# A change to a kernel

A Trainium2 kernel in raw Bass. Each change is traced through the code before it is run; then its result is given, and at the end why.

## The inputs

From the reference program:

~~~python
kernel_name = 'mk_xattn_ffn_d1_seqx_r4_8e1ab7'
~~~

The reference program's inputs, by name, type and shape:

~~~text
x: float32 [64, 256, 256]
ctx_1024: float32 [64, 120, 256]
L0_xattn_Wq: float32 [256, 256]
L0_xattn_bq: float32 [256]
L0_xattn_Wk: float32 [256, 256]
L0_xattn_bk: float32 [256]
L0_xattn_Wv: float32 [256, 256]
L0_xattn_bv: float32 [256]
L0_xattn_ln_gamma: float32 [256]
L0_xattn_ln_beta: float32 [256]
L0_ffn_gate_w: float32 [16, 256]
L0_ffn_expert_w: float32 [16, 256, 256]
L0_ffn_expert_b: float32 [16, 256]
~~~

## The kernel

This version passes the check below. Parts that the changes do not touch are left out, as marked.

~~~python
from contextlib import ExitStack
import concourse.bass as bass
from concourse import mybir
F32 = mybir.dt.float32
F32R = mybir.dt.float32r
BF16 = mybir.dt.bfloat16
I32 = mybir.dt.int32
U32 = mybir.dt.uint32
ALU = mybir.AluOpType
ACT = mybir.ActivationFunctionType
AX_X = mybir.AxisListType.X
P = 128
NB, S, D = 64, 256, 256
SC = 120
NH = 16
E = 16
NT = S // P
KC = D // P
TOK = NB * S
SCALE = (D // NH) ** -0.5
EPS = 1e-5
W0_COL, W1_COL, S_COL, ID_COL, POS_COL, RANK_COL, E0_COL, E1_COL = range(D, D + 8)
ROW = D + 8
FULL = D + ROW
BINS = E // 2
REGION = TOK + P
MIDDLES = BINS * REGION
TILES = TOK // P + BINS
# ... lines 29 to 37 stand in the diff
WHOLE_PAIRS = TOK // P // 2
TRIPS = (WHOLE_PAIRS + BINS) // PAIRS
MIXED = PAIRS - BINS
WARM_START, WARM_ATTEND, WARM_H2, WARM_GATE, WARM_TABLE, WARM_LOADS, WARM_BOUNDARY, WARM_ROWS = 12, 7, 4, 6, 17, 18, 36, 4
# ... lines 42 to 78 left out
def pair_number(k, i, j):
    return i * PAIRS + (k * TRIPS * PAIRS + j)
def mixed_pair(i, j):
    return isinstance(i, int) and i == TRIPS - 1 and MIXED <= j < PAIRS
def rows_loaded(k, i, j):
    n = j % PAIRS
    each_pass = 32 * TRIPS - 16 * (n >= MIXED)
    return i * 32 + (32 * (j // PAIRS) + 32 - 16 * mixed_pair(i, j) + k * each_pass - 16 * (k + 1) * (n == 0))
def put_count(k, i, j):
    n = j % PAIRS
    each_pass = 32 * TRIPS - 16 * (n >= MIXED - 1)
    return i * 32 + (32 * (j // PAIRS) + k * each_pass)
def first_trip(i):
    return isinstance(i, int) and i == 0
def table_reader(nc, eng, table, column, max_val):
    regs = [eng.alloc_register(f"column{column}_{n}") for n in range(V)]
    def read(k, i):
        count = min(P - i * V, V) if isinstance(i, int) else V
        row = column * 2 + k
        eng.load(regs[0:count], table[row:row + 1, bass.ds(i * V, count)])
        return [nc.snap(r, min_val=0, max_val=max_val[k]) for r in regs[0:count]]
# ... lines 100 to 106 stand in the diff
            return ctx.enter_context(nc.sbuf_tensor(name, shape, dt))
        def ps(name, shape, dt=F32):
            return ctx.enter_context(nc.psum_tensor(name, shape, dt))
        def sem(name):
            return ctx.enter_context(nc.semaphore(name))
        ident = sb("ident", [P, P])
# ... lines 113 to 115 left out
        before = sb("before", [P, P], BF16)
        not_before = sb("not_before", [P, P], BF16)
        head_mask = sb("head_mask", [P, KC, P])
# ... lines 119 to 125 stand in the diff
        eps = sb("eps", [P, 1])
        wq = sb("wq", [P, KC, D])
        wg = sb("wg", [P, KC, E])
# ... lines 129 to 141 left out
        pad_facts = sb("pad_facts", [P, 2, E, ROW - D])
        y = sb("y", [P, V, D])
# ... lines 144 to 151 left out
        q_t = sb("q_t", [P, KC, NT, P])
# ... lines 153 to 155 left out
        rows = sb("rows", [P, 4, NT, ROW])
# ... lines 157 to 171 left out
        cnt_i = sb("cnt_i", [P, 2, E], I32)
        cnt_f = sb("cnt_f", [P, 2, E])
        tiles_i = sb("tiles_i", [P, 2, E], I32)
# ... lines 175 to 181 stand in the diff
        reached = sb("reached", [P, 2, E])
# ... lines 183 to 209 stand in the diff
        ps_mg = ps("ps_mg", [P, 512])
        ps_att = ps("ps_att", [P, NT, D])
        ps_h2t = ps("ps_h2t", [P, KC, NT, P])
        ps_rank = ps("ps_rank", [P, 512])
        ktv = ps_mg[:, 0:D]
        logits = ps_mg[:, D:D + NT * E].rearrange("p (t e) -> p t e", e=E)
        rank = ps_rank[:, 0:NT * 2 * E].rearrange("p (t c e) -> p t c e", t=NT, e=E)
        ps_rt = [ps_ht, ps_h2t] + [b[:].rearrange("p (t c n) -> p t c n", t=2, c=KC) for b in (ps_mg, ps_rank)]
        ps_y = [ps_att] + [b[:].rearrange("p (t d) -> p t d", t=2) for b in (ps_q[1], ps_kv, ps_q[0])]
        YB = len(ps_y)
# ... lines 220 to 246 left out
        s_init = sem("dram_fill_written")
        s_prefill = sem("second_bins_filled")
# ... lines 249 to 291 left out
        s_pick = sem("rank_picked")
        s_pos = sem("positions_ready")
        s_end = sem("rank_ends_ready")
# ... lines 295 to 300 stand in the diff
        s_prt0 = sem("first_row_tile_transposed")
        s_rhead0 = sem("first_row_tile_head_ready")
        s_rt0 = sem("first_row_tile_copied")
        s_py0 = sem("first_tile_multiplied")
        s_y0 = sem("first_tile_result_ready")
        s_loc0 = sem("first_second_position_step")
        s_sum0 = sem("first_tile_rows_summed")
        s_mixed = sem("mixed_tiles_found")
        s_weights = sem("mixed_weights_ready")
        s_mixed_loc = sem("mixed_second_position_step")
# ... lines 311 to 316 left out
        s_loc = sem("second_position_step")
        s_part = [sem(f"partial_sums_loaded{n}") for n in range(SPLIT_PAIRS)]
        s_sum2 = sem("pair_rows_summed")
        s_put = [sem(f"pair_rows_put{n}") for n in range(PAIRS)]
# ... lines 321 to 325 left out
        def piece(n):
            return slice(n * E * D // WE_PIECES, (n + 1) * E * D // WE_PIECES)
        def expert(e):
            return slice(e * D, (e + 1) * D)
        def group(g):
            return slice(g * GROUP * D, (g + 1) * GROUP * D)
        block = ctx.enter_context(nc.Block())
        @block.sync
        def _(sp):
            def load(b):
                n = b.buf(4)
                if b.c >= 4:
                    sp.wait_ge(s_xb, (b - 4).times(1, 1))
                    sp.wait_ge(s_h, (b - 4).times(1, 1))
                    sp.wait_ge(s_crest, (b - 4).times(1, 1))
                sp.dma_start(x_sb[:, n], batch_of(x_v, b)).then_inc(s_x[n], 16)
                sp.dma_start(c_sb[:, n], batch_of(ctx_t, b)).then_inc(s_c[n], 16)
            load(Batch(0))
            wkv_of = wkv_t.rearrange("(c p) n -> p c n", p=P)
            for c in range(KC):
                sp.dma_start(wkv[:, c, :], wkv_of[:, c, :]).then_inc(s_wkv[c], 16)
            sp.dma_start(wq[:], wq_t.rearrange("(c p) n -> p c n", p=P)).then_inc(s_wq, 16)
            load(Batch(1))
            sp.dma_start(bq_sb[:], bq).then_inc(s_wq, 16)
            sp.dma_start(kv_bias[:], bkv.partition_broadcast(SC)).then_inc(s_bkv, 16)
            sp.dma_start(beta_sb[:], beta.partition_broadcast(P)).then_inc(s_beta, 16)
            sp.dma_start(gamma_sb[:], gamma.partition_broadcast(P)).then_inc(s_gamma, 16)
            sp.dma_start(wg[:], gate_t.rearrange("(c p) n -> p c n", p=P)).then_inc(s_wg, 16)
            sp.dma_start(be_in[:], be.rearrange("(p n) -> p n", p=P)).then_inc(s_be_in, 16)
            load(Batch(2))
            load(Batch(3))
            sp.dma_start(slab_sum.rearrange("p m j -> p (m j)"), we_slabs[0]).then_inc(s_slab0, 16)
            def prepare_experts(step):
                if step == SUM_STEP + 1:
                    sp.wait_ge(s_less, 2)
                    sp.dma_start(be_dram.rearrange("(p m) -> p m", p=P), be_less[:, 1]).then_inc(s_ebd, 16)
                for n in pieces(step - 4, 1):
                    sp.dma_start(we[:, :, piece(n)],
                                 we_t.rearrange("(c p) n -> p c n", p=P)[:, :, piece(n)]
                                 ).then_inc(s_we[n // (WE_PIECES // 2)], 16)
                if step in (LEAD - 4, LEAD - 3):
                    q = step - (LEAD - 4)
                    spare = bins[0][SPARE + 4 * q * P:SPARE + 4 * (q + 1) * P, :].rearrange("(j p) d -> p j d", p=P)
                    sp.dma_start(spare[:, :, 0:D], zeros[:, 0:D].unsqueeze(1).to_broadcast([P, 4, D])
                                 ).then_inc(s_init, 16)
# ... lines 371 to 387 stand in the diff
                if nxt.exists():
                    load(nxt)
                if s.c < LEAD:
                    prepare_experts(s.c)
                if LEAD <= s.c < LEAD + FILLS:
                    fill_second(s.c - LEAD)
            dense_steps(step, 0, NB)
# ... lines 395 to 400 stand in the diff
            def mixed_rows(k):
                sp.wait_ge(s_mixed, 1)
                sp.load(mixed_regs, mixed_at[0:1, k, :])
                return [nc.snap(r, min_val=0, max_val=(ROWS - P, DUMP - P)[k]) for r in mixed_regs]
# ... lines 405 to 409 left out
            def load_first(k, i):
                firsts = rows_of(k, i)
                for j in range(PAIRS):
                    if not first_trip(i):
                        sp.wait_ge(s_put[j], put_count(k, i, j))
                    for t in range(1 if mixed_pair(i, j) else 2):
                        sp.dma_start(row_in[:, 2 * j + t, D:FULL], bins[k][bass.ds(firsts[2 * j + t], P), :]
                                     ).then_inc(s_in0 if first_trip(i) and j + t == 0 else s_in[j], 16)
            def load_second(k, i):
                firsts = rows_of(k, i)
                def load_part(j, low, high, landed):
                    for t in range(2 * j, 2 * j + (1 if mixed_pair(i, j) else 2)):
                        first = first_trip(i) and t == 0 and landed is s_in[0]
                        sp.dma_start(row_in[:, t, low:high], bins[k][bass.ds(firsts[t], P), low:high]
                                     ).then_inc(s_in0 if first else landed, 16)
                if first_trip(i):
                    for j in range(PAIRS):
                        sp.wait_ge(s_put[j], put_count(1, 0, j))
                    load_part(0, D, FULL, s_in[0])
                    for j in range(1, SPLIT_PAIRS):
                        load_part(j, D, FULL, s_in[j])
                        load_part(j - 1, 0, D, s_part[j - 1])
                    load_part(SPLIT_PAIRS - 1, 0, D, s_part[SPLIT_PAIRS - 1])
                    for j in range(SPLIT_PAIRS, PAIRS):
                        load_part(j, 0, FULL, s_in[j])
                else:
                    for j in range(PAIRS):
                        sp.wait_ge(s_sum2, pair_number(k, i, j) - PAIRS + 1)
                        load_part(j, 0, FULL, s_in[j])
            expert_bodies(sp, load_first, 0, peel_first=1, peel_last=1)
            expert_bodies(sp, load_second, 1, peel_first=1, peel_last=1)
            for j in range(PAIRS):
                sp.wait_ge(s_put[j], put_count(2, 0, j))
        @block.gpsimd
        def _(pool):
            steps = [0]
            def done(ins):
                steps[0] += 1
                ins.then_inc(s_step, 1)
                pool.wait_ge(s_step, steps[0])
            done(pool.memset(ident[:], 0.0))
            pool.affine_select(out=ident[:], in_=ident[:], compare_op=ALU.not_equal, fill=1.0, base=0,
                               pattern=[[-1, P]], channel_multiplier=1).then_inc(s_ident, 1)
# ... lines 453 to 455 left out
            done(pool.affine_select(out=before[:], in_=ones_bf[:], compare_op=ALU.is_gt, fill=0.0, base=0,
                                    pattern=[[1, P]], channel_multiplier=-1))
            done(pool.affine_select(out=not_before[:], in_=ones_bf[:], compare_op=ALU.is_ge, fill=0.0, base=0,
                                    pattern=[[-1, P]], channel_multiplier=1))
            def context_rest(b):
# ... lines 461 to 463 left out
                pool.tensor_tensor(c_rest[:, b.buf(2)], c_sb[:, b.buf(4)],
                                   c_head[:, b.buf(2)].bitcast(F32),
                                   ALU.subtract).then_inc(s_crest, 1)
# ... lines 467 to 470 left out
            done(pool.affine_select(out=mask, in_=mask, compare_op=ALU.is_ge, fill=0.0, base=0,
                                    pattern=[[0, KC], [-G, P // G], [0, G]], channel_multiplier=1))
            pool.affine_select(out=mask, in_=mask, compare_op=ALU.is_ge, fill=0.0, base=G - 1,
# ... lines 474 to 481 stand in the diff
            base = bin_base[:].rearrange("p t c (r o) -> p t c r o", o=2)
            for t in range(NT):
                done(pool.iota(base[:, t, 0, :, 0], [[-REGION, BINS]], base=1 - REGION, channel_multiplier=0,
                               allow_small_or_imprecise_dtypes=True))
# ... lines 486 to 496 stand in the diff
            done(pool.memset(rows[:, :, :, D:ROW], 0.0))
            ids = rows[:].bitcast(I32)[:, :, :, ID_COL]
            pool.iota(ids, [[S, 4], [1, NT]], base=0, channel_multiplier=NT).then_inc(s_const, 1)
            pool.wait_ge(s_beta, 16)
            def make_pads():
                pool.wait_ge(s_const, 1)
                done(pool.memset(zeros[:], 0.0))
                done(pool.memset(pad_facts[:], 0.0))
# ... lines 505 to 511 stand in the diff
                    pool.wait_ge(s_slab0, 16)
                else:
                    pool.wait_ge(s_slab, 16 * (n - 1))
                pool.dma_start(slab_sum.rearrange("p m j -> p (m j)"), we_slabs[n], accum_op=ALU.add
                               ).then_inc(s_slab, 16)
            def add_bias(g):
# ... lines 518 to 522 left out
                pool.dma_start(we[:, :, group(g)],
                               be_dram[group(g)].partition_broadcast(P).unsqueeze(1).to_broadcast([P, KC, GROUP * D]),
# ... lines 525 to 528 left out
            def step(s):
# ... lines 530 to 534 left out
                if s.exists():
                    n = s.buf(2)
                    pool.wait_ge(s_x[s.buf(4)], s.uses(4, 16))
                    pool.tensor_tensor(x_beta[:, n], x_sb[:, s.buf(4)],
                                       beta_sb[:].unsqueeze(1).to_broadcast([P, NT, D]),
# ... lines 540 to 543 left out
                if f.exists():
                    r = rows[:, f.buf(4)]
                    if f.c >= 4:
                        pool.wait_ge(s_row[f.buf(4)], (f - 4).uses(4, 32))
                        ids = r[:, :, ID_COL].bitcast(I32)
# ... lines 549 to 551 left out
                    if f.c < NB - 1:
                        pool.wait_ge(s_w0, f.times(1, 1))
                        pool.tensor_tensor(r[:, :, W1_COL], r[:, :, W0_COL], exps[:, :, E + 1], ALU.mult).then_inc(s_w1, 1)
# ... lines 555 to 559 left out
                    if f.c == 0:
                        pool.wait_ge(s_init, 32)
                    for t in range(NT):
                        pool.indirect_dma_start(
                            out=bins[0], in_=r[:, t, :],
                            out_offset=bass.IndirectOffsetOnAxis(
                                ap=r[:, t, POS_COL:POS_COL + 1].bitcast(I32), axis=0),
# ... lines 567 to 576 left out
            pool.wait_ge(s_prefill, 2 * 16 * FILLS)
            def put(k, i):
                for j in range(PAIRS):
                    first = first_trip(i) and j == 0
                    if not first:
                        pool.wait_ge(s_sum2, pair_number(k, i, j) + 1)
                        settle(pool, s_passed)
                    last = isinstance(i, int) and i == TRIPS - 1
                    for t in range(2 * j, 2 * j + (1 if last and j >= MIXED - 1 else 2)):
                        if first:
                            pool.wait_ge(s_sum2 if t else s_sum0, pair_number(k, i, j) + 1 if t else k + 1)
                            settle(pool, s_passed)
                        pool.indirect_dma_start(
                            out=bins[1] if k == 0 else out, in_=row_in[:, t, :] if k == 0 else y[:, t, :],
                            out_offset=bass.IndirectOffsetOnAxis(ap=put_at[:, t:t + 1], axis=0),
# ... lines 592 to 595 left out
        def _(pe):
# ... lines 597 to 599 left out
            def start_ranks():
                pe.wait_ge(s_const, 1)
                pe.matmul(ps_rank[:, 0:NT * 2 * E], ones_row[:], bin_base[0:1].rearrange("o t c e -> o (t c e)"),
# ... lines 603 to 619 left out
            def attend(b):
# ... lines 621 to 624 left out
                for t in range(NT):
                    for c in range(KC):
                        mm = pe.matmul(ps_att[:, t, c * P:(c + 1) * P], q_t[:, c, t, :], kvm[:, c, :],
                                       start=True, stop=True)
                mm.then_inc(s_patt, 1)
            def transpose_h(b):
# ... lines 631 to 635 left out
                for c in range(KC):
                    for t in range(NT):
                        mm = pe.transpose(ps_ht[:, c, t, :], h[:, b.buf(4), t, c * P:(c + 1) * P], ident[:])
# ... lines 639 to 658 left out
            def transpose_h2(b):
# ... lines 660 to 662 left out
                for c in range(KC):
                    for t in range(NT):
                        mm = pe.transpose(ps_h2t[:, c, t, :], rows[:, b.buf(4), t, c * P:(c + 1) * P], ident[:])
# ... lines 666 to 722 left out
                    gate(s - 2)
            dense_steps(step, 0, NB + 3)
            close_ranks(Batch(NB - 1)).then_inc(s_end, 1)
# ... lines 726 to 731 stand in the diff
                    at = D + c * P
                    mm = pe.transpose(bank[:, t, c, :],
                                      row_in[:, 2 * (j % PAIRS) + t, at:at + P], ident[:])
                return mm
            def transpose_rows(k, i, j):
                pe.wait_ge(s_in[j % PAIRS], rows_loaded(k, i, j))
# ... lines 738 to 744 left out
            def offsets(k, i):
                at = places(k, i)
                if isinstance(i, int) and i == TRIPS - 1:
                    pe.load(expert_regs, expert_at[:])
                    at = at + [nc.snap(r, min_val=0, max_val=(E - 1) * D) for r in expert_regs]
                return at
# ... lines 751 to 758 left out
            def products_tile(j, t, at, bank):
                return products_with(j, t, bass.ds(at[2 * j + t], D), bank[:, t, :])
            def products(k, i, j, at):
                pe.wait_ge(s_rt, pair_number(k, i, j) + 1)
                bank = ps_y[j % YB]
                if mixed_pair(i, j):
                    for o in range(2):
                        mm = products_with(j, 0, bass.ds(at[2 * j + o], D), bank[:, o, :])
                else:
                    products_tile(j, 0, at, bank)
                    mm = products_tile(j, 1, at, bank)
                mm.then_inc(s_py, 1)
            def first_pair(k, at, bank):
# ... lines 772 to 777 left out
                products_tile(0, 0, at, first_y[0]).then_inc(s_py0, 1)
                transpose_rows(k, 0, 1)
                pe.wait_ge(s_rt, pair_number(k, 0, 0) + 1)
                products_tile(0, 1, at, first_y[1]).then_inc(s_py, 1)
            def multiply(k, i):
                at = first_at if first_trip(i) else offsets(k, i)
                for j in range(PAIRS):
                    starting = first_trip(i) and j < 2
                    ending = isinstance(i, int) and i == TRIPS - 1 and j >= PAIRS - 2
                    if not starting and not ending:
                        transpose_rows(k, i, j + 2)
# ... lines 789 to 794 stand in the diff
                if k == 1:
                    keep_warm(ps_rank, WARM_BOUNDARY)
                first_at = offsets(k, 0)
                first_pair(k, first_at, (ps_q[0], ps_rank)[k])
                expert_bodies(pe, multiply, k, peel_first=1, peel_last=1)
        @block.scalar
        def _(act):
# ... lines 802 to 818 left out
            def copy_q(b, dc):
# ... lines 820 to 824 left out
                act.activation(q_t[:, dc, :, :].rearrange("p t n -> p (t n)"), ps_q[dc][:, 0:S], ACT.Identity,
# ... lines 826 to 903 left out
            def head_rows(k, i, j):
                number = pair_number(k, i, j)
                act.wait_ge(s_prt, number + 1)
                if not (isinstance(number, int) and number < RB):
                    act.wait_ge(s_py, number + 1 - RB)
                tiles = slice(0, 1 if mixed_pair(i, j) else 2)
                act.activation(row_head[:, j % RB, tiles], ps_rt[j % RB][:, tiles], ACT.Copy).then_inc(s_rhead, 1)
# ... lines 911 to 913 left out
            def weigh(k, i, j):
                act.wait_ge(s_py, pair_number(k, i, j) + 1)
                bank = ps_y[j % YB]
                if mixed_pair(i, j):
                    act.wait_ge(s_weights, k * BINS // 2 + (j - MIXED) // 2 + 1)
# ... lines 919 to 925 left out
            def first_pairs(k):
                number = pair_number(k, 0, 0)
                act.wait_ge(s_prt0, k + 1)
                if k == 1:
                    act.wait_ge(s_py, number + 1 - RB)
                act.activation(row_head[:, 0, 0], first_rt[0][:, 0], ACT.Copy).then_inc(s_rhead0, 1)
                act.wait_ge(s_prt, number + 1)
# ... lines 933 to 936 left out
                act.wait_ge(s_py, number + 1)
# ... lines 938 to 952 left out
        def _(dve):
# ... lines 954 to 958 left out
            def mean_shift(n, b):
                dve.wait_ge(s_rstd[n], b.times(1, 1))
                dve.scalar_tensor_tensor(out=nmr[:], in0=st[:, n, b.buf(2), :, 1], scalar=-1.0,
                                         in1=rstd[:, n, b.buf(2), :], op0=ALU.mult, op1=ALU.mult).then_inc(s_nmr[n], 1)
            def copy_scores(b):
# ... lines 964 to 966 left out
                dve.tensor_tensor(scores, logits, rstd[:, 2, b.buf(2), :].unsqueeze(2).to_broadcast([P, NT, E]),
                                  ALU.mult).then_inc(s_sc, 1)
# ... lines 969 to 972 left out
            def score_gaps(b):
                dve.wait_ge(s_top, b.times(1, 1))
                dve.tensor_tensor(gaps[:], scores_top[:, :, 0:E + 2], top[:, :, 0:1].to_broadcast([P, NT, E + 2]),
                                  ALU.subtract).then_inc(s_gap, 1)
# ... lines 977 to 987 left out
            def sum_exps(b):
                dve.wait_ge(s_exp, b.times(1, 1))
                dve.tensor_reduce(sums[:], exps[:, :, 0:E], AX_X, ALU.add).then_inc(s_sums, 1)
# ... lines 991 to 993 left out
            def first_weights(b):
                dve.wait_ge(s_inv, b.times(1, 1))
                dve.tensor_tensor(rows[:, b.buf(4), :, W0_COL], inverse[:], rstd[:, 2, b.buf(2), :],
                                  ALU.mult).then_inc(s_w0, 1)
            def second_weights(b):
                dve.wait_ge(s_w0, b.times(1, 1))
                r = rows[:, b.buf(4)]
                dve.tensor_tensor(r[:, :, W1_COL], r[:, :, W0_COL], exps[:, :, E + 1], ALU.mult).then_inc(s_w1, 1)
            def pick_ranks(b):
                dve.wait_ge(s_prk, b.times(1, 1))
                dve.tensor_tensor(picked[:], rank.rearrange("p t c e -> p (t c) e"),
                                  onehot[:, b.buf(2)].rearrange("p t c e -> p (t c) e"),
                                  ALU.mult).then_inc(s_pick, 1)
# ... lines 1007 to 1024 left out
            def mask_ktv(b):
# ... lines 1026 to 1028 left out
                dve.tensor_tensor(kvm[:].rearrange("p c n -> p (c n)"), ktv,
                                  head_mask[:].rearrange("p c n -> p (c n)"), ALU.mult).then_inc(s_m, 1)
# ... lines 1031 to 1037 left out
            def finish_x1(b):
# ... lines 1039 to 1043 left out
                for t in range(NT):
                    dve.scalar_tensor_tensor(out=x1[:, b.buf(2), t, :], in0=scaled[:, t, :],
                                             scalar=rstd[:, 1, b.buf(2), t:t + 1],
                                             in1=x_beta[:, b.buf(2), t, :], op0=ALU.mult,
                                             op1=ALU.add).then_inc(s_x1, 1)
            def centre_gate():
                dve.wait_ge(s_gsum, 1)
                dve.scalar_tensor_tensor(out=wg_centred[:], in0=ps_fold[:, 0:E].unsqueeze(1).to_broadcast([P, KC, E]),
                                         scalar=1.0 / D, in1=wg[:], op0=ALU.mult, op1=ALU.add).then_inc(s_gfold, 1)
            def bias_less_sums():
                dve.wait_ge(s_slab, 16 * (SLABS - 1))
                dve.wait_ge(s_be_in, 16)
                dve.tensor_reduce(w_sums[:], slab_sum, AX_X, ALU.add).then_inc(s_wsum, 1)
                dve.wait_ge(s_wsum, 1)
                dve.tensor_tensor(be_less[:, 0], be_in[:], w_sums[:], ALU.subtract).then_inc(s_less, 1)
                dve.wait_ge(s_less, 1)
                dve.tensor_scalar(be_less[:, 1], be_less[:, 0], 1.0 / D, None, ALU.mult).then_inc(s_less, 1)
            def step(s):
                p, b, f, nxt = s - 1, s - 2, s - 3, s + 1
                if s.c == 0:
                    for c in range(KC):
# ... lines 1065 to 1067 left out
                        dve.tensor_tensor(wkv_rest[:, c, :], wkv[:, c, :], wkv_head[:, c, :].bitcast(F32),
                                          ALU.subtract).then_inc(s_wkvr, 1)
# ... lines 1070 to 1125 left out
            def done(*ins):
                steps[0] += 1
                ins[-1].then_inc(s_tab, 1)
                dve.wait_ge(s_tab, steps[0])
# ... lines 1130 to 1132 left out
            sh = shift[:, 0, 0:E].rearrange("p (r o) -> p r o", o=2)
            ends = totals[:, 0].rearrange("p (r o) -> p r o", o=2)
            many, tp, first_runs, upto_pairs = [b.rearrange("p c (r o) -> p c r o", o=2)
# ... lines 1136 to 1138 left out
            done(dve.tensor_tensor(cnt_f[:], totals, base_less[:], ALU.subtract),
                 dve.tensor_tensor(cnt_i[:], totals, base_less[:], ALU.subtract))
            done(dve.tensor_scalar(tiles_i[:], cnt_i[:], bits, None, ALU.logical_shift_right))
            dve.tensor_scalar(first_runs[:, :, :, 0], ceilings[:, :, :, 0], -1.0, 0.0, ALU.add, ALU.max)
# ... lines 1143 to 1150 stand in the diff
            dve.tensor_scalar(first_runs[:, :, :, 1], left_i[:], -1.0, 0.0, ALU.add, ALU.max)
            done(dve.tensor_scalar(tp[:, :, :, 1], left_i[:], -1.0, 0.0, ALU.add, ALU.max))
            dve.tensor_scalar(sh[:, :, 0], ends[:, :, 0], -1.0, 1.0, ALU.mult, ALU.add)
            dve.scalar_tensor_tensor(out=sh[:, :, 1], in0=tp[:, 0, :, 1], scalar=-float(P), in1=ends[:, :, 1],
                                     op0=ALU.mult, op1=ALU.add)
# ... lines 1156 to 1160 left out
            done(dve.tensor_scalar(shift[:, 0, E:E + 1], upto[:, 0, E - 1:E], -float(P), float(SPARE), ALU.mult, ALU.add),
                 dve.tensor_tensor(before_e, upto, tiles_f[:], ALU.subtract))
            done(dve.scalar_tensor_tensor(out=shift[:, 0, 0:E], in0=before_e[:, 0], scalar=-float(P),
                                          in1=shift[:, 0, 0:E], op0=ALU.mult, op1=ALU.add),
# ... lines 1165 to 1175 stand in the diff
            before_pairs, upto_pairs = [b.rearrange("p c (r o) -> p c r o", o=2) for b in (before_e, upto)]
            gone = shift[:, 1, 0:E].rearrange("p (r o) -> p r o", o=2)[:, :, 0]
# ... lines 1178 to 1210 stand in the diff
                dve.tensor_tensor(here, iota_e[:].unsqueeze(1).to_broadcast([P, many, E]),
                                  facts[:, :, E1_COL:E1_COL + 1].to_broadcast([P, many, E]), ALU.is_equal).then_inc(done, 1)
                dve.wait_ge(done, at + 1)
                dve.tensor_tensor(worth, here, base1[:].unsqueeze(1).to_broadcast([P, many, E]),
                                  ALU.mult).then_inc(done, 1)
# ... lines 1216 to 1233 stand in the diff
                w = D + (W0_COL, W1_COL)[k]
                dve.tensor_tensor(mixed_weights[:, :, bins],
# ... lines 1236 to 1242 stand in the diff
                                                scalar=row_in[:, slot, D + S_COL:D + S_COL + 1],
                                                in1=bank[:, t, :], op0=ALU.subtract, op1=ALU.add)
            def place_pair(j):
                pair = slice(2 * j, 2 * j + 2)
                dve.tensor_copy(put_at[:, pair], row_in[:, pair, D + ID_COL].bitcast(I32))
            def sum_rows(k, i, j):
                number = pair_number(k, i, j)
                dve.wait_ge(s_y, number + 1)
                if mixed_pair(i, j):
# ... lines 1252 to 1255 left out
                    else:
                        dve.wait_ge(s_put[j], put_count(k, i, j))
                        dve.tensor_copy(put_at[:, slot:slot + 1], row_in[:, slot, D + ID_COL:D + ID_COL + 1].bitcast(I32))
# ... lines 1259 to 1261 left out
                    dve.wait_ge(s_half, k * BINS + j - MIXED + 1)
                    at = dve.tensor_tensor(total, bank[:, 1, :], total, ALU.add)
                elif k == 0:
                    sum_tile(j, 0, ps_y[j % YB])
                    at = sum_tile(j, 1, ps_y[j % YB])
                else:
                    if isinstance(number, int) and number < TRIPS * PAIRS + SPLIT_PAIRS:
                        dve.wait_ge(s_part[j], 32)
                    if not (isinstance(number, int) and number < (TRIPS + 1) * PAIRS):
                        dve.wait_ge(s_put[j % PAIRS], put_count(k, i, j))
                    out_of = ps_y[j % YB]
                    j = j % PAIRS
                    pair = slice(2 * j, 2 * j + 2)
                    place_pair(j)
                    at = dve.tensor_tensor(y[:, pair], out_of[:], row_in[:, pair, 0:D], ALU.add)
                at.then_inc(s_sum2, 1)
            def first_pairs(k):
                number = pair_number(k, 0, 0)
# ... lines 1280 to 1282 left out
                    return dve.tensor_tensor(y[:, t], first_y[t][:, t, :], row_in[:, t, 0:D], ALU.add)
                for t, (headed, rested, count) in enumerate(((s_rhead0, s_rt0, k + 1), (s_rhead, s_rt, number + 1))):
                    dve.wait_ge(headed, count)
# ... lines 1286 to 1292 stand in the diff
                dve.wait_ge(s_y0, k + 1)
                sum_one(0).then_inc(s_sum0, 1)
                rest_rows(k, 0, 1)
# ... lines 1296 to 1307 stand in the diff
                for j in range(4 if first_trip(i) else 0, PAIRS):
                    rest_rows(k, i, j)
# ... lines 1310 to 1316 stand in the diff
                for j in range(PAIRS - 2, PAIRS):
                    sum_rows(k, TRIPS - 1, j)
def kernel(**inputs):
# ... lines 1320 to 1324 left out
    arrays = {
        "x": c(g["x"].reshape(TOK, D)),
# ... lines 1327 to 1340 left out
    args = [nc.dram_tensor(f"in_{n}", a.shape, mybir.dt.from_np(a.dtype), kind="ExternalInput").ap()
            for n, a in arrays.items()]
    out = nc.dram_tensor("out_rows", (OUT_ROWS, D), F32, kind="ExternalOutput").ap()
    build(nc, *args, out)
    r = run_bass_kernel_spmd(nc, [{f"in_{n}": a for n, a in arrays.items()}], core_ids=[0])
    return r.results[0]["out_rows"][0:TOK].reshape(NB, S, D)
~~~

## The check

Each version is built for the chip and then run in the instruction-level simulator with its race detector on. The run must end, and the outputs must be finite and agree with the reference within bounds. A version can fail by a data race, a semaphore race, a deadlock, NaN or inf, wrong values, a read of memory that it has not written, or a refusal by the build. The simulator fills memory that was never written with NaN and refuses most reads of bytes that still belong to an earlier tile. The race detector takes semaphore waits and drains, with what follows from them, as order. Queue order serves between TensorE's matmuls and transposes, except in the row-tile case below; on another engine it does not order a compute instruction's write after an earlier compute instruction's read, whatever the distance. It also counts as data races, when nothing orders them, two engines on one PSUM bank and 32-partition quadrant, reads included; two matmuls from different row tiles of one tiling mode into one bank and quadrant; and two Pool instructions in which different Q7 cores both read or both write the same 16 partitions, the cores being counted from each operand's start partition. A wait on an engine's compute instruction covers its earlier compute instructions. Most reads of SBUF or PSUM bytes last written under another tensor's name are refused, padding included.

## Change 1, to the kernel above

~~~diff
--- before.py
+++ after.py
@@ -29,9 +29,10 @@
 SPARE = (BINS + 1) * REGION
 ROWS = SPARE + BINS * P
 PAD_ID = TOK
-OUT_ROWS = TOK + 2 * E * P
+OUT_ROWS = TOK + TILES * P
 DUMP = TILES * P
-LEAD, FILLS, FACTS = 12, 34, 8
+BUMP = DUMP + 2 * E * P
+LEAD, FILLS = 12, 34
 V = 24
 PAIRS = V // 2
 FILL = TILES // FILLS
@@ -100,7 +101,7 @@
     return read
 def build(nc, x, ctx_t, wkv_t, wq_t, gate_t, we_t, we_slabs, bkv, be, bq, gamma, beta, out):
     bins = [nc.dram_tensor("bins0", [ROWS, ROW], F32, kind="Internal").ap(),
-            nc.dram_tensor("bins1", [DUMP + 2 * E * P, FULL], F32, kind="Internal").ap()]
+            nc.dram_tensor("bins1", [BUMP + TILES * P, FULL], F32, kind="Internal").ap()]
     be_dram = nc.dram_tensor("be_dram", [E * D], F32, kind="Internal").ap()
     with ExitStack() as ctx:
         def sb(name, shape, dt=F32):
@@ -119,7 +120,6 @@
         iota_e = sb("iota_e", [P, E])
         id_step = sb("id_step", [P, NT], I32)
         tile_no = sb("tile_no", [P, 1])
-        dump_of = sb("dump_of", [P, BINS])
         bin_base = sb("bin_base", [P, NT, 2, E])
         base_less = sb("base_less", [P, 2, E])
         expert_at = sb("expert_at", [1, E], I32)
@@ -175,7 +175,6 @@
         tiles_f = sb("tiles_f", [P, 2, E])
         over = sb("over", [P, 2, BINS])
         left_i = sb("left_i", [P, 2, BINS], I32)
-        left_f = sb("left_f", [P, 2, BINS])
         scan = sb("scan", [P, 2, 2, E // 2 + E])
         shift = sb("shift", [P, 2, E + 1])
         delta = sb("delta", [P, 2, E])
@@ -183,27 +182,33 @@
         reached_d = sb("reached_d", [P, 2, E])
         found = sb("found", [P, 2, 2])
         table = sb("table", [4, P], I32)
-        early = sb("early", [P, BINS])
-        edges = sb("edges", [P, 2, 3, BINS])
-        behind = sb("behind", [P, 2, 3, BINS])
+        floor_step = sb("floor_step", [P, E])
+        reached_f = sb("reached_f", [P, E])
+        floor = sb("floor", [P, 1])
+        cut = sb("cut", [P, 2, BINS])
         masks = sb("masks", [P, 2, 2, BINS])
-        valid = sb("valid", [P, BINS])
         mixed_at = sb("mixed_at", [P, 2, BINS], I32)
         mixed_weights = sb("mixed_weights", [P, 2, BINS])
-        place_of = sb("place_of", [P, 2, 2])
         base1 = sb("base1", [P, E])
         marks = sb("marks", [P, 2, 4, E])
         base_of = sb("base_of", [P, 4])
+        there = sb("there", [P, 4])
+        own_bump = sb("own_bump", [P, TILES])
+        bump = sb("bump", [P, TILES])
+        slack = sb("slack", [P, 1])
+        last = sb("last", [P, BINS])
         row_in = sb("row_in", [P, V, FULL])
         row_flat = row_in[:].rearrange("p v r -> p (v r)")
         wkv = row_flat[:, 0:4 * D].rearrange("p (c n) -> p c n", c=KC)
         slab_sum = row_flat[:, 4 * D:8 * D].rearrange("p (m j) -> p m j", m=ROW_CHUNKS)
         we_minus = row_flat[:, 8 * D:8 * D + KC * GROUP * D].rearrange("p (c n) -> p c n", c=KC)
+        tile_facts = row_flat[:, 12 * D:12 * D + TILES * (ROW - D)].rearrange("p (n d) -> p n d", n=TILES)
         put_at = sb("put_at", [P, V], I32)
         row_head = sb("row_head", [P, RB, 2, KC, P], F32R)
         row_rest = sb("row_rest", [P, RB, 2, KC, P], F32R)
         wkv_head, wkv_rest = [b[:].rearrange("p b t c n -> p (b t c n)")[:, 0:KC * 2 * D]
                               .rearrange("p (c n) -> p c n", c=KC) for b in (row_head, row_rest)]
+        new_rows = q_t[:, 0, 0, :]
         ps_ht = ps("ps_ht", [P, KC, NT, P])
         ps_kv = ps("ps_kv", [P, 2 * D])
         ps_q = [ps(f"ps_q{n}", [P, 512]) for n in range(KC)]
@@ -295,6 +300,9 @@
         s_tab = sem("table_step")
         s_found = sem("table_columns_ready")
         s_tt = sem("table_transposed")
+        s_new = sem("new_rows_of_tiles_ready")
+        s_spread = sem("new_rows_spread")
+        s_bump = sem("repeated_rows_marked")
         s_table = sem("table_placed")
         s_in = [sem(f"row_pair_loaded{n}") for n in range(PAIRS)]
         s_in0 = sem("first_row_tile_loaded")
@@ -371,17 +379,15 @@
                     sp.dma_start(spare[:, :, D:ROW], pad_facts[:, 1, 4 * q:4 * q + 4, :]).then_inc(s_init, 16)
                 if step == 0:
                     sp.wait_ge(s_const, 2)
-                    ends = bins[0][0:MIDDLES, :].rearrange("(r n) d -> n r d", n=REGION)[REGION - P:REGION]
+                    ends = bins[0][REGION:REGION + MIDDLES, :].rearrange("(r n) d -> n r d", n=REGION)[0:P]
                     sp.dma_start(ends[:, :, 0:D], zeros[:, 0:D].unsqueeze(1).to_broadcast([P, BINS, D])
                                  ).then_inc(s_init, 16)
-                    sp.dma_start(ends[:, :, D:ROW], pad_facts[:, 0, 0:BINS, :]).then_inc(s_init, 16)
-            facts_of_all = pad_facts[:].rearrange("p a e d -> p (a e) d")
+                    sp.dma_start(ends[:, :, D:ROW], pad_facts[:, 0, BINS:2 * BINS, :]).then_inc(s_init, 16)
             def fill_second(n):
-                j = n % FACTS
                 rows1 = bins[1][n * FILL * P:(n + 1) * FILL * P, :].rearrange("(n p) d -> p n d", p=P)
                 sp.dma_start(rows1[:, :, 0:2 * D], zeros[:].unsqueeze(1).to_broadcast([P, FILL, 2 * D])
                              ).then_inc(s_prefill, 16)
-                sp.dma_start(rows1[:, :, 2 * D:FULL], facts_of_all[:, j * FILL:(j + 1) * FILL, :]
+                sp.dma_start(rows1[:, :, 2 * D:FULL], tile_facts[:, n * FILL:(n + 1) * FILL, :]
                              ).then_inc(s_prefill, 16)
             def step(s):
                 nxt = s + 4
@@ -395,6 +401,7 @@
             for n in range(4):
                 sp.wait_ge(s_row[n], 32 * (NB // 4))
             sp.wait_ge(s_init, 2 * 16 * 3)
+            sp.wait_ge(s_prefill, 2 * 16 * FILLS)
             sp.wait_ge(s_table, 1)
             first_rows = table_reader(nc, sp, table, 0, [ROWS - P, DUMP - P])
             mixed_regs = [sp.alloc_register(f"mixed_{n}") for n in range(BINS)]
@@ -474,8 +481,6 @@
                                pattern=[[0, KC], [G, P // G], [0, G]], channel_multiplier=-1).then_inc(s_mask, 1)
             done(pool.iota(iota_e[:], [[1, E]], base=0, channel_multiplier=0,
                            allow_small_or_imprecise_dtypes=True))
-            done(pool.iota(dump_of[:], [[P, BINS]], base=DUMP + BINS * P, channel_multiplier=1,
-                           allow_small_or_imprecise_dtypes=True))
             done(pool.iota(tile_no[:], [[P, 1]], base=0, channel_multiplier=1,
                            allow_small_or_imprecise_dtypes=True))
             done(pool.memset(bin_base[:], 0.0))
@@ -486,11 +491,15 @@
                 done(pool.iota(base[:, t, 0, :, 1], [[REGION, BINS]], base=REGION, channel_multiplier=0,
                                allow_small_or_imprecise_dtypes=True))
             done(pool.memset(shift[:, 1, 0:1], 0.0))
+            done(pool.iota(own_bump[:], [[P, TILES]], base=BUMP, channel_multiplier=1,
+                           allow_small_or_imprecise_dtypes=True))
             done(pool.iota(expert_at[:], [[D, E]], base=0, channel_multiplier=0))
             done(pool.iota(shift[:, 1, 1:E + 1].rearrange("p (q o) -> p q o", o=2), [[P, BINS], [0, 2]], base=P,
                            channel_multiplier=0, allow_small_or_imprecise_dtypes=True))
-            done(pool.memset(edges[:, 1, 0, :], 0.0))
-            done(pool.memset(edges[:, 1, 2, :], float(P)))
+            steps_of = floor_step[:].rearrange("p (r o) -> p r o", o=2)
+            for o, sign in enumerate((1, -1)):
+                done(pool.iota(steps_of[:, :, o], [[sign * REGION, BINS]], base=sign * REGION, channel_multiplier=0,
+                               allow_small_or_imprecise_dtypes=True))
             done(pool.tensor_scalar(base_less[:], bin_base[:, 0], float(1 - P), None, ALU.add))
             done(pool.memset(scan[:, :, :, 0:E // 2], 0.0))
             done(pool.iota(id_step[:], [[0, NT]], base=4 * S, channel_multiplier=0))
@@ -505,7 +514,8 @@
                 done(pool.memset(pad_facts[:, :, :, E1_COL - D], -1.0))
                 number = pad_facts[:].bitcast(I32)
                 done(pool.iota(number[:, :, :, RANK_COL - D], [[E * P, 2], [P, E]], base=DUMP, channel_multiplier=1))
-                pool.iota(number[:, :, :, ID_COL - D], [[E * P, 2], [P, E]], base=PAD_ID,
+                done(pool.memset(tile_facts, 0.0))
+                pool.iota(tile_facts.bitcast(I32)[:, :, ID_COL - D], [[P, TILES]], base=PAD_ID,
                           channel_multiplier=1).then_inc(s_const, 1)
             def add_slab(n):
                 if n == 1:
@@ -726,6 +736,8 @@
             keep_warm(ps_q[0], WARM_TABLE)
             pe.wait_ge(s_found, 1)
             pe.transpose(ps_kv[0:4, 0:P], found[:].rearrange("p q c -> p (q c)"), ident[:]).then_inc(s_tt, 1)
+            pe.wait_ge(s_new, 1)
+            pe.matmul(ps_rank[:, 0:P], new_rows, ident[:], start=True, stop=True).then_inc(s_spread, 1)
             keep_warm(ps_q[0], WARM_LOADS)
             def transpose_tile(j, t, bank):
                 for c in range(KC):
@@ -789,6 +801,8 @@
                     if not (first_trip(i) and j == 0):
                         products(k, i, j, at)
                     if starting:
+                        if k == 0 and j + 2 == 3:
+                            pe.wait_ge(s_bump, 2)
                         transpose_rows(k, i, j + 2)
             pe.wait_ge(s_wrest, 16 * GROUPS)
             for k in range(2):
@@ -1143,8 +1157,6 @@
             done(dve.tensor_scalar(tp[:, :, :, 0], ceilings[:, :, :, 0], -1.0, 0.0, ALU.add, ALU.max))
             done(dve.scalar_tensor_tensor(out=over[:], in0=tp[:, :, :, 0], scalar=-float(P), in1=many[:, :, :, 0],
                                           op0=ALU.mult, op1=ALU.add))
-            dve.scalar_tensor_tensor(out=left_f[:], in0=over[:], scalar=float(1 - P), in1=many[:, :, :, 1],
-                                     op0=ALU.add, op1=ALU.add)
             done(dve.scalar_tensor_tensor(out=left_i[:], in0=over[:], scalar=float(1 - P), in1=many[:, :, :, 1],
                                           op0=ALU.add, op1=ALU.add))
             done(dve.tensor_scalar(left_i[:], left_i[:], bits, None, ALU.logical_shift_right))
@@ -1165,11 +1177,16 @@
                  dve.tensor_tensor(reached[:], tile_no[:].unsqueeze(2).to_broadcast([P, 2, E]), upto, ALU.is_ge))
             done(dve.tensor_tensor(delta[:], shift[:, :, 1:E + 1], shift[:, :, 0:E], ALU.subtract),
                  dve.tensor_reduce(found[:, 1], reached[:], AX_X, ALU.add))
-            done(dve.tensor_tensor(reached_d[:], reached[:], delta[:], ALU.mult))
-            done(dve.tensor_reduce(found[:, 0], reached_d[:], AX_X, ALU.add))
-            done(dve.tensor_tensor(found[:, 0], found[:, 0], shift[:, :, 0], ALU.add))
-            dve.scalar_tensor_tensor(out=found[:, 0], in0=tile_no[:].to_broadcast([P, 2]),
-                                     scalar=float(P), in1=found[:, 0], op0=ALU.mult, op1=ALU.add)
+            done(dve.tensor_tensor(reached_f[:], reached[:, 0], floor_step[:], ALU.mult),
+                 dve.tensor_tensor(reached_d[:], reached[:], delta[:], ALU.mult))
+            done(dve.tensor_reduce(floor[:], reached_f[:], AX_X, ALU.add),
+                 dve.tensor_reduce(found[:, 0], reached_d[:], AX_X, ALU.add))
+            done(dve.scalar_tensor_tensor(out=found[:, 0], in0=tile_no[:].to_broadcast([P, 2]),
+                                          scalar=float(P), in1=found[:, 0], op0=ALU.mult, op1=ALU.add))
+            dve.scalar_tensor_tensor(out=slack[:], in0=found[:, 0, 0:1], scalar=shift[:, 0, 0:1], in1=floor[:],
+                                     op0=ALU.add, op1=ALU.subtract)
+            dve.scalar_tensor_tensor(out=found[:, 0, 0:1], in0=found[:, 0, 0:1], scalar=shift[:, 0, 0:1], in1=floor[:],
+                                     op0=ALU.add, op1=ALU.max)
             dve.tensor_scalar(found[:, 1], found[:, 1], float(E - 1), float(D), ALU.min,
                               ALU.mult).then_inc(s_found, 1)
             bases = base1[:].rearrange("p (r o) -> p r o", o=2)
@@ -1178,33 +1195,34 @@
             middles = bin_base[:, 0, 0].rearrange("p (r o) -> p r o", o=2)[:, :, 1]
             done(dve.scalar_tensor_tensor(out=bases[:, :, 0], in0=before_pairs[:, 1, :, 0], scalar=float(P), in1=gone,
                                           op0=ALU.mult, op1=ALU.add))
+            dve.tensor_scalar(new_rows, slack[:].to_broadcast([P, P]), float(P), float(P), ALU.add,
+                              ALU.min).then_inc(s_new, 1)
             done(dve.scalar_tensor_tensor(out=bases[:, :, 1], in0=many[:, 1, :, 0], scalar=float(1 - P),
                                           in1=bases[:, :, 0], op0=ALU.add, op1=ALU.add))
             dve.wait_ge(s_tt, 1)
             dve.tensor_copy(table[:], ps_kv[0:4, 0:P]).then_inc(s_table, 1)
-            done(dve.tensor_scalar(early[:], left_f[:, 0], float(1 - 2 * P), 0.0, ALU.add, ALU.min),
-                 dve.tensor_scalar(edges[:, 1, 1], over[:, 1], float(1 - P), None, ALU.add))
-            dve.tensor_scalar(edges[:, 0, 0], early[:], -1.0, None, ALU.mult)
-            done(dve.scalar_tensor_tensor(out=edges[:, 0, 1], in0=over[:, 0], scalar=float(1 - P), in1=early[:],
-                                          op0=ALU.add, op1=ALU.subtract),
-                 dve.scalar_tensor_tensor(out=valid[:], in0=tp[:, 0, :, 1], scalar=-float(P), in1=many[:, 0, :, 1],
+            done(dve.tensor_scalar(cut[:], over[:], float(1 - P), None, ALU.add),
+                 dve.scalar_tensor_tensor(out=last[:], in0=tp[:, 0, :, 1], scalar=-float(P), in1=many[:, 0, :, 1],
                                           op0=ALU.mult, op1=ALU.add))
+            done(dve.tensor_scalar(last[:], last[:], float(1 - P), 0.0, ALU.add, ALU.max))
+            done(dve.tensor_tensor(last[:], last[:], cut[:, 0], ALU.add))
             dve.scalar_tensor_tensor(out=mixed_at[:, 1], in0=upto_pairs[:, 1, :, 0], scalar=float(P), in1=gone,
                                      op0=ALU.mult, op1=ALU.add)
-            dve.tensor_tensor(mixed_at[:, 0], middles, edges[:, 0, 1], ALU.subtract).then_inc(s_mixed, 1)
-            done(dve.scalar_tensor_tensor(out=edges[:, 0, 2], in0=valid[:], scalar=float(1 - P), in1=edges[:, 0, 1],
-                                          op0=ALU.add, op1=ALU.add))
-            done(dve.tensor_tensor(behind[:].rearrange("p c n q -> p (c n q)"),
-                                   tile_no[:].to_broadcast([P, 2 * 3 * BINS]),
-                                   edges[:].rearrange("p c n q -> p (c n q)"), ALU.is_ge))
-            done(dve.tensor_tensor(masks[:], behind[:, :, 0:2], behind[:, :, 1:3], ALU.subtract),
-                 dve.tensor_tensor(valid[:], behind[:, 0, 0], behind[:, 0, 2], ALU.subtract))
+            dve.tensor_tensor(mixed_at[:, 0], middles, cut[:, 0], ALU.subtract).then_inc(s_mixed, 1)
+            for o, side in enumerate((ALU.is_lt, ALU.is_ge)):
+                i = dve.tensor_tensor(masks[:, :, o], tile_no[:].unsqueeze(2).to_broadcast([P, 2, BINS]), cut[:], side)
+            done(i)
+            dve.wait_ge(s_spread, 1)
+            for these, limit in ((slice(0, P), ps_rank[:, 0:P]), (slice(P, TILES), last[:])):
+                dve.scalar_tensor_tensor(out=bump[:, these], in0=limit, scalar=tile_no[:, 0:1], in1=own_bump[:, these],
+                                         op0=ALU.is_le, op1=ALU.mult).then_inc(s_bump, 1)
+            dve.wait_ge(s_bump, 2)
             def rest_rows(k, i, j):
                 dve.wait_ge(s_rhead, pair_number(k, i, j) + 1)
                 tiles = slice(0, 1 if mixed_pair(i, j) else 2)
                 dve.tensor_tensor(row_rest[:, j % RB, tiles], ps_rt[j % RB][:, tiles],
                                   row_head[:, j % RB, tiles].bitcast(F32), ALU.subtract).then_inc(s_rt, 1)
-            def locate(tiles, done, at, bins=None):
+            def locate(tiles, first, done, at):
                 many = len(range(tiles.start, tiles.stop, tiles.step or 1))
                 facts = row_in[:, tiles, D:FULL]
                 here, worth = marks[:, 0, 0:many], marks[:, 1, 0:many]
@@ -1216,18 +1234,10 @@
                 dve.wait_ge(done, at + 2)
                 dve.tensor_reduce(base_of[:, 0:many], worth, AX_X, ALU.add).then_inc(done, 1)
                 dve.wait_ge(done, at + 3)
-                ranks = facts[:, :, RANK_COL].bitcast(I32)
-                if bins is None:
-                    dve.tensor_tensor(put_at[:, tiles], base_of[:, 0:many], ranks, ALU.add)
-                else:
-                    there, kept = place_of[:, 0, 0:many], place_of[:, 1, 0:many]
-                    dve.tensor_tensor(there, base_of[:, 0:many], ranks, ALU.add).then_inc(done, 1)
-                    dve.wait_ge(done, at + 4)
-                    dve.tensor_tensor(kept, there, dump_of[:, bins], ALU.subtract).then_inc(done, 1)
-                    dve.wait_ge(done, at + 5)
-                    dve.tensor_tensor(there, kept, valid[:, bins], ALU.mult).then_inc(done, 1)
-                    dve.wait_ge(done, at + 6)
-                    dve.tensor_tensor(put_at[:, tiles], there, dump_of[:, bins], ALU.add)
+                dve.tensor_tensor(there[:, 0:many], base_of[:, 0:many], facts[:, :, RANK_COL].bitcast(I32),
+                                  ALU.add).then_inc(done, 1)
+                dve.wait_ge(done, at + 4)
+                dve.tensor_tensor(put_at[:, tiles], there[:, 0:many], bump[:, bass.ds(first, many)], ALU.max)
             def mixed_pairs(k, j):
                 bins = slice(j - 1 - MIXED, j + 1 - MIXED)
                 tiles = slice(2 * j - 2, 2 * j + 1, 2)
@@ -1236,7 +1246,7 @@
                                   row_in[:, tiles, w].unsqueeze(1).to_broadcast([P, 2, 2]),
                                   masks[:, k, :, bins], ALU.mult).then_inc(s_weights, 1)
                 if k == 0:
-                    locate(tiles, s_mixed_loc, 3 * (j - 1 - MIXED), bins)
+                    locate(tiles, P + j - 1 - MIXED, s_mixed_loc, 4 * (j - 1 - MIXED) // 2)
             def sum_tile(j, t, bank):
                 slot = 2 * (j % PAIRS) + t
                 return dve.scalar_tensor_tensor(out=row_in[:, slot, 0:D], in0=row_in[:, slot, D:2 * D],
@@ -1286,7 +1296,7 @@
                     dve.tensor_tensor(row_rest[:, 0, t], first_rt[t][:, t], row_head[:, 0, t].bitcast(F32),
                                       ALU.subtract).then_inc(rested, 1)
                 if k == 0:
-                    locate(slice(0, 2), s_loc0, 0)
+                    locate(slice(0, 2), 0, s_loc0, 0)
                 else:
                     dve.wait_ge(s_part[0], 32)
                     place_pair(0)
@@ -1296,12 +1306,12 @@
                 dve.wait_ge(s_y, number + 1)
                 sum_one(1).then_inc(s_sum2, 1)
                 if k == 0:
-                    locate(slice(2, 4), s_loc0, 3)
+                    locate(slice(2, 4), 2, s_loc0, 4)
                 rest_rows(k, 0, 2)
                 sum_rows(k, 0, 1)
                 rest_rows(k, 0, 3)
                 if k == 0:
-                    locate(slice(4, 8), s_loc, 0)
+                    locate(slice(4, 8), 4, s_loc, 0)
             def choice(k, i):
                 if first_trip(i):
                     first_pairs(k)
@@ -1310,7 +1320,8 @@
                     if j % 2 == 1 and mixed_pair(i, j):
                         mixed_pairs(k, j)
                     elif k == 0 and j % 2 == 1:
-                        locate(slice(2 * j - 2, 2 * j + 2), s_loc, i * (3 * PAIRS // 2) + 3 * (j // 2) - 3)
+                        locate(slice(2 * j - 2, 2 * j + 2), i * V + (2 * j - 2), s_loc,
+                               i * (4 * PAIRS // 2) + (4 * (j // 2) - 4))
                     sum_rows(k, i, j - 2)
             for k in range(2):
                 expert_bodies(dve, choice, k, peel_first=1, peel_last=1)
~~~

### Trace

1. Hunks in order, without judgement.
   - Constants: `OUT_ROWS = TOK + TILES * P`, new `BUMP = DUMP + 2 * E * P`, `FACTS` gone; `bins1` grows to `BUMP + TILES * P` rows.
   - SBUF: drops `dump_of`, `left_f`, `early`, `edges`, `behind`, `valid`, `place_of`. Adds `floor_step`, `reached_f`, `floor`, `cut`, `there`, `own_bump`, `bump`, `slack`, `last`, the view `tile_facts` in `row_in`, and `new_rows` in `q_t`.
   - Semaphores: `s_new`, `s_spread`, `s_bump`.
   - SP: the filled ends of `bins0` move, `fill_second` reads `tile_facts`, and a wait on `s_prefill` is added.
   - Pool: new iotas for `own_bump` and `floor_step`; `make_pads` fills `tile_facts`.
   - PE: a matmul into `ps_rank`, and a wait `s_bump >= 2`.
   - DVE: the table arithmetic is rewritten; `locate` takes `first` and does four counted steps.

2. Sizes. TOK = 16384, BINS = 8, so TILES = 128 + 8 = 136. FILL = 136 / 34 = 4. FULL = 520, so a partition of `row_in` holds 24 * 520 = 12480 elements. `tile_facts` covers 3072 to 3072 + 136 * 8 = 4160, inside it. `we_minus` ends at 2048 + 512 * GROUP. GROUP stands in omitted lines; only GROUP above 2 would overlap, so nothing is charged here.

3. Do the fills see complete facts? `done(pool.memset(tile_facts, 0.0))` waits, then the ID iota increments `s_const`. SP waits `s_const` >= 2 at step 0, before the fills at steps 12 to 45. The last fill takes tiles 132 to 135. SP later waits `s_prefill` >= 2 * 16 * 34 = 1088 before any row load overwrites `row_in`. That added wait closes the view's lifetime.

4. Pads of `pad_facts` no longer get an ID, so it is 0. Could result row 0 be overwritten? A pad has E1 = -1, so `here` is 0 for every expert, the base is 0, and the place is at least its RANK, so at least DUMP. The second pass starts no tile above `DUMP - P`, so that ID is never used. The IDs of `bins1` fills run from 16384 to 16384 + 136 * 128 - 1, exactly up to `OUT_ROWS`.

5. Bump bounds: `own_bump` is BUMP + 128 n + p for n up to 135, at most BUMP + 17407. `bins1` has BUMP + 17408 rows, enough for every n.

6. `locate` counts.
   - `s_loc0`: at 0, then 4.
   - `s_loc`, trip 0: `locate(slice(4, 8), 4, s_loc, 0)`, then j = 5, 7, 9, 11 with at = 4, 8, 12, 16, reaching 20. Trip 1, j = 1: at = 24 + 0 - 4 = 20. The middle trip 3, j = 1, gives 68. Trip 5, j = 3, gives 120, reaching 124. They match four increments each.
   - `s_mixed_loc`: j = 5, 7, 9, 11 give 0, 4, 8, 12.
   - Bump columns: trip 5, j = 3 uses 124 to 127; mixed j = 11 uses 134 and 135. All are inside 136.

7. `there` is read by the uncounted `put_at` instruction. The next `locate` first waits `done >= at + 1` on a later DVE instruction, which covers that read, before `there` is written again. The same holds for `base_of`.

8. `new_rows` reuses `q_t[:, 0, 0, :]`. Its readers are `attend` matmuls, which precede `close_ranks(...).then_inc(s_end, 1)` on PE. More directly, DVE's own `dve.wait_ge(s_tt, 1)` comes after the `new_rows` write, so it cannot serve. The DVE wait on `s_end` is in left-out lines, but the totals need it. This is left unresolved and not counted as a fault.

9. The spread: `pe.matmul(ps_rank[:, 0:P], new_rows, ident[:], start=True, stop=True)` computes the transpose of `new_rows` times identity. Every `new_rows` column holds the same per-tile number, so output [m, n] is tile n's value: a broadcast over partitions, 128 fp32 in one bank. Both operands are fp32 in SBUF, hence legal. DVE waits `s_spread` before reading the bank.

10. Who next writes `ps_rank`? `ps_rt[3]` does, for pair 3. With k = 0 and j = 1, PE waits `s_bump` >= 2, after both bump instructions. `keep_warm` names `ps_q[0]`, and the first pair at k = 0 uses `ps_q[0]`. No bank conflict is visible. DVE's path to `s_bump` needs `s_tt` and `s_spread`, both given by PE before that wait, so there is no cycle.

11. The `found` arithmetic. The first statement is closed by `done(dve.scalar_tensor_tensor(out=found[:, 0], ...))`, so its result is visible. Then come two instructions with nothing between them:
   - `dve.scalar_tensor_tensor(out=slack[:], in0=found[:, 0, 0:1], scalar=shift[:, 0, 0:1], in1=floor[:], ...)` reads 4 bytes of `found` per partition.
   - `dve.scalar_tensor_tensor(out=found[:, 0, 0:1], in0=found[:, 0, 0:1], ...)` writes those same 4 bytes.
   Is the write ordered after the earlier read? The first instruction carries no increment and the second has no wait before it. The preceding `done` covers only the earlier instruction; the `s_found` increment follows both. The check says queue order outside TensorE does not order a write after an earlier read. The Trainium skill's VectorE page says the DRAIN gap between DVE operations is not a data-visibility fence. It measures read-after-write there, so the check's own rule decides this case.

12. Does another relation order them? The second reads `shift`, `floor` and `found`, none produced by the first, and `slack` is not an input of it. No drain is printed. The removed code had one `found[:, 0]` instruction here, reading and writing within itself after a `done`, so the hazard is new. This code is straight-line and runs once, so it is met on every run.

13. Other new neighbours. `slack` is read by the `new_rows` instruction after the `bases[:, :, 0]` `done`, which covers it. `last` is rewritten in place only after a `done` each time. `cut` is written before the `done` that its readers follow. The two bump instructions write disjoint columns, 0:128 and 128:136, and the wait `s_bump` >= 2 precedes `locate`.

14. Weighing. Counts, bounds, facts lifetime and the bank hand-over hold as far as printed. The one finding is the unordered write of `found[:, 0, 0:1]` behind its read by the `slack` instruction. Values would probably come out right on an in-order engine, but the race detector is expected to report this pair before any output is compared. The forecast is a data race.

Verdict before the run: it fails with a data race (chance of passing: 8 in 100).

### Result

The version passed the check.

## Why change 1 passed

A near version failed with a data race:

~~~text
RaceCondition: Single-core race (core 0)
READ(slack) without proper synchronization with prior op WRITE(slack) which is DVE instruction #1511, but this READ is only synchronized with DVE instructions through #1510.
Prior Instruction I-17636 : DVE TensorScalarPtr wait:S[table_step]>=17 out=[dt.float32@slack_set:[[1, 128], [1, 1]]] in=[dt.float32@found_set:[[4, 128], [1, 1]], dt.float32@shift_set:[[34, 128], [1, 1]], dt.float32@floor_set:[[1, 128], [1, 1]]] op0=AluOpType.add reverse0=False op1=AluOpType.subtract reverse1=False apply_transpose=False is_tensor_scalar_addr=False is_scalar_tensor_tensor=True is_tensor_tensor_scan=False negate_second_output=False 
[cut]
~~~

From that version to this one (the hunks that bear on the fault; 5 others are left out):

~~~diff
--- before.py
+++ after.py
@@ -1193,8 +1194,8 @@
             gone = shift[:, 1, 0:E].rearrange("p (r o) -> p r o", o=2)[:, :, 0]
             middles = bin_base[:, 0, 0].rearrange("p (r o) -> p r o", o=2)[:, :, 1]
+            done(dve.scalar_tensor_tensor(out=bases[:, :, 0], in0=before_pairs[:, 1, :, 0], scalar=float(P), in1=gone,
+                                          op0=ALU.mult, op1=ALU.add))
             dve.tensor_scalar(new_rows, slack[:].to_broadcast([P, P]), float(P), float(P), ALU.add,
                               ALU.min).then_inc(s_new, 1)
-            done(dve.scalar_tensor_tensor(out=bases[:, :, 0], in0=before_pairs[:, 1, :, 0], scalar=float(P), in1=gone,
-                                          op0=ALU.mult, op1=ALU.add))
             done(dve.scalar_tensor_tensor(out=bases[:, :, 1], in0=many[:, 1, :, 0], scalar=float(1 - P),
                                           in1=bases[:, :, 0], op0=ALU.add, op1=ALU.add))
~~~

The most fragile place is `slack`. A DVE instruction with no increment writes it, and `new_rows` reads it on the same engine. Between them now stands `done(dve.scalar_tensor_tensor(out=bases[:, :, 0], ...))`. Its `then_inc(s_tab, 1)` and `dve.wait_ge(s_tab, steps[0])` cover DVE's earlier instructions, the `slack` write included.

The near version issued `dve.tensor_scalar(new_rows, slack[:].to_broadcast([P, P]), ...)` before that `done`. Its message names the write of `slack` as DVE instruction #1511 and says that the read was synchronized only through #1510. Swapping the two statements closes exactly this pair. The deciding rule, that a wait on a compute instruction covers its engine's earlier compute instructions, comes from the check. The Trainium skill's VectorE page supports the need for it: DRAIN does not make a same-engine read after a write safe, and a `[P,1]` statistic used as the next op's scalar operand was read stale.

The pair on `found[:, 0, 0:1]`, read for `slack` and then rewritten, drew no report in the run that passed. The prints do not say why the detector accepts it. One possibility, not run, is that the rewriting instruction reads the same bytes itself. The pass does not settle how that pair behaves on the chip.

The trace in hindsight. Step 11 went wrong, and step 12 built on it. Step 11 took `in0=found[:, 0, 0:1]` for `slack`, followed by `out=found[:, 0, 0:1]`, as a pair that the detector must report, and step 14 gave that pair the whole verdict. The check's text, read literally, supports step 11, but the run contradicts that application. The trace assumed without checking that the second instruction's own `in0=found[:, 0, 0:1]` made no difference. That operand was printed and called for less certainty, though the printed code alone does not prove the pair accepted.

Step 11 also cited the DRAIN warning, but said itself that the measurement was of a read after a write and rested the case on the check's rule. Step 13 did reach the real risk and closed it with the right line, the `bases[:, :, 0]` `done`. Steps 2, 5 and 6 recount correctly: 136 tiles, FILL 4, `s_loc` at 20, 68 and 120, and mixed counts 0, 4, 8 and 12.

To carry over. When an uncounted DVE instruction produces a value, check that a counted compute instruction and its wait, or an explicit drain, stand between it and the first reader on DVE. Keep that read-after-write test apart from an in-place rewrite behind another reader, which this detector did not report here.
